# A change to a kernel

A Trainium2 kernel in raw Bass. Each change is traced through the code before it is run; then its result is given, and at the end why.

## The inputs

From the reference program:

~~~python
kernel_name = 'mk_flamingo_gated_d4_seqx_r8_7a48c4'
~~~

The reference program's inputs, by name, type and shape:

~~~text
x: float32 [8, 128, 128]
ctx_1024: float32 [8, 77, 128]
mask_Bx1xS2_ik0: int32 [8, 1, 77]
mask_Bx1xSxS2_ik1: int32 [8, 1, 128, 77]
g_xattn: float32 [4]
g_ffn: float32 [4]
L0_xattn_Wu: float32 [128, 32]
L0_xattn_Wv: float32 [128, 32]
L0_ffn_gate_w: float32 [8, 128]
L0_ffn_wg: float32 [8, 128, 176]
L0_ffn_wu: float32 [8, 128, 176]
L0_ffn_wd: float32 [8, 176, 128]
L0_ffn_swg: float32 [128, 352]
L0_ffn_swu: float32 [128, 352]
L0_ffn_swd: float32 [352, 128]
L1_xattn_Wq: float32 [128, 128]
L1_xattn_bq: float32 [128]
L1_ffn_ln_g: float32 [128]
L1_ffn_ln_b: float32 [128]
L1_ffn_router_w: float32 [128, 8]
L1_ffn_up_W: float32 [8, 128, 512]
L1_ffn_up_b: float32 [8, 512]
L1_ffn_down_W: float32 [8, 512, 128]
L1_ffn_down_b: float32 [8, 128]
L1_ffn_spec0_W: float32 [2, 512, 512]
L1_ffn_spec0_b: float32 [2, 512]
L1_ffn_ln0_g: float32 [2, 512]
L1_ffn_ln0_b: float32 [2, 512]
L1_ffn_spec1a_W: float32 [2, 512, 256]
L1_ffn_spec1a_b: float32 [2, 256]
L1_ffn_spec1b_W: float32 [2, 256, 512]
L1_ffn_spec1b_b: float32 [2, 512]
L1_ffn_ln1_g: float32 [2, 512]
L1_ffn_ln1_b: float32 [2, 512]
L1_ffn_spec2_W: float32 [2, 512, 512]
L1_ffn_spec2_b: float32 [2, 512]
L2_xattn_W: float32 [128, 256]
L2_xattn_b: float32 [128]
L2_ffn_w_gate: float32 [352, 128]
L2_ffn_w_up: float32 [352, 128]
L2_ffn_w_down: float32 [128, 352]
L3_xattn_Wq: float32 [8, 8]
L3_xattn_Wk: float32 [8, 8]
L3_xattn_Wv: float32 [8, 8]
L3_xattn_Wo: float32 [128, 128]
L3_xattn_bo: float32 [128]
L3_ffn_router_w: float32 [128, 8]
L3_ffn_router_b: float32 [8]
L3_ffn_w1: float32 [8, 128, 512]
L3_ffn_b1: float32 [8, 512]
L3_ffn_w2: float32 [8, 512, 128]
L3_ffn_b2: float32 [8, 128]
~~~

## The kernel

This version passes the check below. Parts that the changes do not touch are left out, as marked.

~~~python
import numpy as np
import concourse.bass as bass
from concourse import mybir
from contextlib import ExitStack
B, S, D = 8, 128, 128
T = B * S
KC = 77
NH, DK = 16, 8
R0 = 32
E = 8
HALF = 512
TH = HALF // S
# ... lines 13 to 22 left out
RING = (0, 1, 2, 3, 6, 7)
# ... lines 24 to 31 left out
def plan():
    areas = []
    at = dict(raw=0)
    def area(unit, kind, base, cols, rows=128):
        raw = at["raw"] if at["raw"] + cols <= RAWCOLS else 0
        at["raw"] = raw + cols
        areas.append(dict(unit=unit, kind=kind, base=base, cols=cols, rows=rows, raw=raw, n=len(areas)))
# ... lines 39 to 59 left out
        return dict(kind=kind, layer=layer, e=e, h=h, i=i, unit=unit, **more)
    def strips(unit, kinds=None):
        out = []
        for a in areas:
            if a["unit"] == unit and (kinds is None or a["kind"] in kinds):
                n = -(-a["cols"] // HALF)
                for k in range(n):
                    c0, c1 = a["cols"] * k // n, a["cols"] * (k + 1) // n
                    out.append(dict(kind="split", layer=None, unit=unit, area=a, c0=c0, c1=c1, last=k == n - 1))
        return out
# ... lines 70 to 75 stand in the diff
    for n in range(len(x) + 2):
        a = group("gate_up", 0, *x[n], TH) if n < len(x) else []
        b = group("turn0", 0, *x[n - 1], 3, buf=(n - 1) % 4) if 1 <= n <= len(x) else []
        c = group("down0", 0, *x[n - 2], 3, buf=(n - 2) % 4) if n >= 2 else []
# ... lines 80 to 87 left out
    def down_of(layer, e, h, buf):
        g = group("down", layer, e, h, 4, buf=buf)
        turned = [piece("wgt", layer, e, k, 0) for k in range(2)]
# ... lines 91 to 96 left out
    def with_weighing(order):
        out, seen, due = [], set(), []
        for s in order:
            out.append(s)
            if s["kind"] == "spread" or s["kind"] == "down" and s["i"] == 3:
# ... lines 102 to 104 left out
                seen.add(key)
            elif due and s["kind"] in JOBS:
                s = due.pop(0)
                out.append(piece("weigh", s["layer"], s["e"], s["h"], 0))
        return out + [piece("weigh", s["layer"], s["e"], s["h"], 0) for s in due]
# ... lines 110 to 116 stand in the diff
        nxt = up(e + 1, 0) if e + 1 < E else []
        if e + 1 >= E:
            new = []
        elif e % 4 == 2:
            new = strips(E0P + e + 1)
        elif e % 4 == 3:
            new = strips(E0P + e + 1, ("up", "down"))
# ... lines 124 to 152 left out
    for n in range(len(x) + 2):
        a = group("up", 3, *x[n], 4, buf=n % 4) if n < len(x) else []
        for m in a:
            m["hi"] = "act" if m["i"] % 2 == 0 else "dve"
# ... lines 157 to 164 stand in the diff
    n = dict(spread=0, weigh=0, job=0, act=0, dve=0, hid=0, down=0, norm=0, strip=0, add=0)
    readers, slot_free = [], []
    for layer in (0, 1, 3):
        for s in before[layer] + order[layer]:
# ... lines 169 to 215 left out
def program(nc, a, out):
# ... lines 217 to 219 left out
    BEFORE, ORDER, READERS, SLOT_FREE, AREAS = plan()
    NRING = len(RING)
# ... lines 222 to 225 left out
        u, kind = r["unit"], r["kind"]
# ... lines 227 to 234 left out
        layer, e = (1, u - E0P) if u < E0P + E else (3, u - E0P - E)
# ... lines 236 to 254 left out
    with ctx:
        def sb(name, shape, dt=fp32):
            return ctx.enter_context(nc.sbuf_tensor(name, shape, dt))
        def sem(name):
            return ctx.enter_context(nc.semaphore(name))
        X = sb("X", [128, B, D])
        XN = sb("XN", [128, B, D])
# ... lines 262 to 266 left out
        CT = sb("CT", [128, B * KC])
# ... lines 268 to 277 left out
        def over(name, i, shape):
            return nc.alloc_sbuf_tensor_at(name, shape, fp32, offset=hidden_at + i * hidden_bytes)
# ... lines 280 to 286 stand in the diff
        BDK = nc.alloc_sbuf_tensor_at("BDK", [128, 2, NH * KC], fp32, offset=turned_at)
# ... lines 288 to 324 left out
        RW1 = sb("RW1", [128, E])
# ... lines 326 to 341 left out
        RW3 = sb("RW3", [128, E])
# ... lines 343 to 364 left out
        PS = [ctx.enter_context(nc.psum_tensor(f"PS{i}", [128, HALF], fp32)) for i in range(8)]
        in_x, in_ctx, in_first, in_small = sem("in_x"), sem("in_ctx"), sem("in_first"), sem("in_small")
        in_rows = sem("in_rows")
        in_w2 = sem("in_w2")
        mask1_in, mask3_in = sem("mask1_in"), sem("mask3_in")
        loaded = [sem(f"loaded{r['n']}") for r in AREAS]
        pool_const, pool_step = sem("pool_const"), sem("pool_step")
        dve_step, act_step = sem("dve_step"), sem("act_step")
        const_copied = sem("const_copied")
        var_ready, rstd_ready, xn_ready = sem("var_ready"), sem("rstd_ready"), sem("xn_ready")
        xnt_full, xt_ready = sem("xnt_full"), sem("xt_ready")
        xth_ready, xtl_ready = sem("xth_ready"), sem("xtl_ready")
        ctxt_full, ct_ready = sem("ctxt_full"), sem("ct_ready")
        tg_ready = sem("tg_ready")
        a0_up, a0_upc, a0_s, a0_sub, a0_exp = sem("a0_up"), sem("a0_upc"), sem("a0_s"), sem("a0_sub"), sem("a0_exp")
        a0_pt, a0_ptc, a0_o = sem("a0_pt"), sem("a0_ptc"), sem("a0_o")
        q_full, q_ready = sem("q_full"), sem("q_ready")
        v1_ready, k3_full, k3_ready, v3_full, v3_ready = (sem("v1_ready"), sem("k3_full"), sem("k3_ready"),
                                                          sem("v3_full"), sem("v3_ready"))
        bd3_ready = sem("bd3_ready")
        bdk_ready, s_full, sub_done, exp_done = sem("bdk_ready"), sem("s_full"), sem("sub_done"), sem("exp_done")
        pt_full, pt_act, pt_dve, o_full, o_done = sem("pt_full"), sem("pt_act"), sem("pt_dve"), sem("o_full"), sem("o_done")
        ont_full, ont_ready, wo_full = sem("ont_full"), sem("ont_ready"), sem("wo_full")
        max_done = sem("max_done")
        csb_ready, a2_full = sem("csb_ready"), sem("a2_full")
        logit_full, dif_ready, gate_exp = sem("logit_full"), sem("dif_ready"), sem("gate_exp")
        wg_ready, wgs_ready = sem("wg_ready"), sem("wgs_ready")
        hi_done, lo_done = sem("hi_done"), sem("lo_done")
        y0_full, y0_copied, y_turned = sem("y0_full"), sem("y0_copied"), sem("y_turned")
        y_added, x_done = sem("y_added"), sem("x_done")
        act_high = sem("act_high")
        ring_full, act_freed, dve_freed = sem("ring_full"), sem("act_freed"), sem("dve_freed")
        split_done, down_full, down_free = sem("split_done"), sem("down_full"), sem("down_free")
        tvar_ready, trstd_ready, norm_done = sem("tvar_ready"), sem("trstd_ready"), sem("norm_done")
        wq_ready, wq_full, wq_copied, xq_ready = sem("wq_ready"), sem("wq_full"), sem("wq_copied"), sem("xq_ready")
        f2_up, f2_silu, f2_q, f2_t, f2_tc, f2_down = (sem("f2_up"), sem("f2_silu"), sem("f2_q"), sem("f2_t"),
                                                      sem("f2_tc"), sem("f2_down"))
        f2_used = sem("f2_used")
        row_ready, rowr_zero = sem("row_ready"), sem("rowr_zero")
        stored = sem("stored")
        def copied_out(g):
            return (pt_dve, g // NG + 1) if g % NG == NG - 1 else (pt_act, (NG - 1) * (g // NG) + g % NG + 1)
        def unit_used(eng, unit):
            if unit < E0P:
                eng.wait_ge(y0_full, 2)
            else:
                eng.wait_ge(down_full, max(s["down"] for layer in (1, 3) for s in ORDER[layer]
                                           if s["kind"] == "down" and s["unit"] == unit))
        def reader(j):
            name, n = READERS[j]
            return {"act": act_freed, "dve": dve_freed, "split": split_done}[name], n
        def weights(r, c0, c1, rows=None):
            rows = r["rows"] if rows is None else rows
            return WH[0:rows, r["base"] + c0:r["base"] + c1], WL[0:rows, r["base"] + c0:r["base"] + c1]
# ... lines 419 to 449 left out
        def _(sp):
            sp.dma_start(X[:, :, :], a["x"].rearrange("b p d -> p b d")).then_inc(in_x, 16)
# ... lines 452 to 454 left out
            for r in AREAS:
                if r["after_strip"]:
                    sp.wait_ge(lo_done, r["after_strip"])
                for c, n, src in area_loads(r):
# ... lines 459 to 461 left out
                    sp.dma_start(dst, src).then_inc(loaded[r["n"]], 16)
                if r["unit"] == 1 and r["kind"] == "down_rest":
                    for dst, src in SMALL:
                        sp.dma_start(dst, src).then_inc(in_small, 16)
                if r["unit"] == E0P and r["kind"] == "up":
                    for dst, src in LAYER2:
                        sp.dma_start(dst, src).then_inc(in_w2, 16)
                    sp.wait_ge(y0_full, 2)
                    for dst, src in ROWS:
                        sp.dma_start(dst, src).then_inc(in_rows, 16)
# ... lines 472 to 475 left out
            for h in range(2):
                sp.wait_ge(x_done, h + 1)
                sp.dma_start(out[TH * h:TH * h + TH].rearrange("b p d -> p b d"),
                             X[:, TH * h:TH * h + TH, :]).then_inc(stored, 16)
            sp.wait_ge(stored, 32)
        @block.gpsimd
        def _(pool):
            steps = [0]
            def step(ins):
                steps[0] += 1
                ins.then_inc(pool_step, 1)
                pool.wait_ge(pool_step, steps[0])
# ... lines 488 to 494 left out
            step(g.affine_select(out=HM[:, :], in_=HM[:, :], compare_op=ALU.is_ge, fill=0.0, base=0,
                                 pattern=[[-DK, NH]], channel_multiplier=1))
            g.affine_select(out=HM[:, :], in_=HM[:, :], compare_op=ALU.is_ge, fill=0.0, base=DK - 1,
                            pattern=[[DK, NH]], channel_multiplier=-1).then_inc(pool_const, 1)
            g.memset(MHALF[:, :], -0.5).then_inc(pool_const, 1)
            for e in range(E):
# ... lines 501 to 510 stand in the diff
# ... lines 511 to 514 left out
            def mixture(layer):
                for s in ORDER[layer]:
# ... lines 517 to 522 left out
                    elif s["kind"] == "weigh" and s["e"] > 0:
# ... lines 524 to 526 left out
                        if s["add"] > 1:
                            pool.wait_ge(y_added, s["add"] - 1)
                        g.tensor_tensor(y, y, YW[:, (d % 2) * HALF:(d % 2 + 1) * HALF], ALU.add).then_inc(y_added, 1)
# ... lines 530 to 532 left out
            def head_keys(layer, kt, some):
                first = 0 if layer == 1 else B
                for b in some:
                    b += first
                    if b >= 2:
                        pool.wait_ge(s_full, NG * (b - 1))
                    keys = kt[:, (b - first) * KC:(b - first + 1) * KC].rearrange("p (o k) -> p o k", o=1)
                    heads = HM[:, :].rearrange("p (h o) -> p h o", o=1)
# ... lines 541 to 547 stand in the diff
                                     base=-32 * k, pattern=[[-1, E]], channel_multiplier=1))
            prepare(0)
            g.memset(ROWr[:, :].bitcast(fp32), 0.0).then_inc(rowr_zero, 1)
            pool.wait_ge(in_ctx, 16)
# ... lines 552 to 575 stand in the diff
            s = nc.scalar
            for dst, src in FIRST:
# ... lines 578 to 585 stand in the diff
                        if affine:
                            last = s.activation(d, PS[6 + h][:, :], ACT.Identity, scale=LNG[:, 0:1], bias=LNG[:, 1:2])
                        else:
                            last = copy(d, PS[6 + h][:, :])
                        last.then_inc(ready, 1)
            def mixture(n, layer):
                for s_ in ORDER[layer]:
                    kind = s_["kind"]
                    if kind in ("split", "quantise", "down", "down0", "spec0", "spec1b", "weigh"):
                        continue
# ... lines 596 to 601 stand in the diff
                    if kind == "wgt":
                        act.wait_ge(ring_full, j + 1)
                        copy(WGT[:, h * HALF:(h + 1) * HALF], bank[0:96, :]).then_inc(act_freed, 1)
                    elif kind == "spread":
# ... lines 606 to 609 left out
                        copy(WB[:, (d % 2) * HALF:(d % 2 + 1) * HALF], bank[:, :]).then_inc(act_freed, 1)
                    elif kind == "gate_up":
# ... lines 612 to 615 left out
                        s.activation(G[:, k % 4, 0:2 * I0], bank[:, 0:2 * I0], ACT.Silu).then_inc(act_freed, 1)
                    elif kind == "turn0":
                        act.wait_ge(ring_full, j + 1)
                        rows = 128 if i < 2 else 2 * I0 - 256
                        copy(HID[s_["buf"]][0][0:rows, i * HALF:(i + 1) * HALF], bank[0:rows, :]).then_inc(act_high, 1)
# ... lines 621 to 658 left out
            for i in range(2):
                act.wait_ge(ctxt_full, i + 1)
                copy(CT[:, i * 4 * KC:(i + 1) * 4 * KC], PS[4 + i][:, 0:4 * KC]).then_inc(ct_ready, 1)
# ... lines 662 to 683 left out
            turned(2)
            act.wait_ge(in_small, SMALL_IN)
            for i in range(2):
# ... lines 687 to 693 stand in the diff
                copy(K3T[:, i * 4 * KC:(i + 1) * 4 * KC], PS[2 + i][:, 0:4 * KC]).then_inc(k3_ready, 1)
            for i in range(2):
                act.wait_ge(v3_full, i + 1)
                last = copy(V1[:, 4 * i:4 * i + 4, :].rearrange("k b (h d) -> k (b h) d", h=NH)[:, :, 0:DK],
# ... lines 698 to 704 left out
                last = copy(W2Q[0:k, 2 * I2 + c * D:2 * I2 + (c + 1) * D], PS[4][0:k, c * D:(c + 1) * D])
# ... lines 706 to 716 stand in the diff
                    copy(HQT[:, m:m + 2 * S], PS[4 + t % 2][:, 0:2 * S])
                    copy(HQT[0:I2 - 256, m + 2 * S:m + 3 * S], PS[4 + t % 2][0:I2 - 256, 2 * S:3 * S]).then_inc(f2_tc, 1)
            turned(6)
# ... lines 720 to 722 left out
            attention(B, float(D) ** -0.5)
# ... lines 724 to 730 stand in the diff
            v = nc.vector
            steps = [0]
            def step(ins):
                steps[0] += 1
                ins.then_inc(dve_step, 1)
            def settle():
                dve.wait_ge(dve_step, steps[0])
            def now(ins):
                step(ins)
                settle()
            def tg(i):
                return TG[:, i:i + 1]
            def stats(n, h, src):
                tiles = range(TH * h, TH * h + TH)
                for t in tiles:
                    step(v.bn_stats(ST[:, t, :], src[:, t, :]))
                settle()
                for t in tiles:
                    step(v.bn_aggr(MV[:, t, :], ST[:, t, :]))
                settle()
# ... lines 751 to 757 stand in the diff
            def norm(n, src, dst, arrive=None):
                for h in range(2):
                    if arrive:
                        arrive(h)
# ... lines 762 to 769 stand in the diff
            def high_part(s):
                r = s["area"]
                if s["strip"] == r["first"]:
# ... lines 773 to 782 left out
            def route(n, layer, part):
# ... lines 784 to 814 left out
                else:
# ... lines 816 to 822 left out
                    v.tensor_scalar(WG[:, :], rt(8), tg(4 + layer), None, ALU.mult).then_inc(wg_ready, 1)
# ... lines 824 to 832 left out
            def mixture(n, layer):
                late = []
                def weigh(s):
# ... lines 836 to 841 left out
                    else:
                        dst = YW[:, at]
                        if s["add"] > 2:
                            dve.wait_ge(y_added, s["add"] - 2)
                    db = DB1 if layer == 1 else DB3
                    v.scalar_tensor_tensor(dst, PS[4 + d % 2][:, :], db[:, e:e + 1], WB[:, at],
                                           ALU.add, ALU.mult).then_inc(down_free, 1)
                def tile_stats(s):
                    i = TH * s["h"] + s["i"]
                    bank = PS[RING[s["job"] % NRING]]
                    dve.wait_ge(ring_full, s["job"] + 1)
                    now(v.bn_stats(ST[:, i, :], bank[:, :]))
                    now(v.bn_aggr(MV[:, i, :], ST[:, i, :]))
                    v.tensor_scalar(VE[:, i:i + 1], MV[:, i, 1:2], EPS, None, ALU.add).then_inc(tvar_ready, 1)
                def tile_scale(s):
                    i = TH * s["h"] + s["i"]
                    bank = PS[RING[s["job"] % NRING]]
                    dve.wait_ge(trstd_ready, s["norm"])
                    v.tensor_scalar(SN[:, s["h"], s["i"] * F1:(s["i"] + 1) * F1], bank[:, :], MV[:, i, 0:1],
                                    RSTD[:, i:i + 1], ALU.subtract, ALU.mult).then_inc(dve_freed, 1)
                for s in ORDER[layer]:
                    kind, i, j = s["kind"], s.get("i"), s["job"]
                    h, e = s.get("h"), s.get("e")
                    ready, late = late, []
                    if kind == "split":
# ... lines 867 to 872 stand in the diff
                        bank = PS[RING[(j + 1) % NRING]]
                        k = s["dve"] - 1
                        dve.wait_ge(act_freed, s["act"])
                        dve.wait_ge(ring_full, j + 2)
                        t = TH * h + i
                        if e == 0:
                            parts = [(0, 2 * I0, tg(4))]
# ... lines 880 to 882 left out
                        for at, width, w in parts:
                            c = slice(at, at + width)
                            last = v.scalar_tensor_tensor(SN[:, h, i * 2 * I0 + at:i * 2 * I0 + at + width],
                                                          bank[:, c], w, G[:, k % 4, c], ALU.mult, ALU.mult)
                        last.then_inc(dve_freed, 1)
                    elif kind == "turn0":
                        bank = PS[RING[j % NRING]]
                        rows = 128 if i < 2 else 2 * I0 - 256
                        hi, lo = (m[0:rows, i * HALF:(i + 1) * HALF] for m in HID[s["buf"]])
                        dve.wait_ge(act_high, s["hid"])
                        v.tensor_tensor(lo, bank[0:rows, :], hi.bitcast(fp32), ALU.subtract).then_inc(split_done, 1)
                    elif kind in ("up", "spec1a", "spec2", "turn"):
                        hi, lo = (m[:, i * HALF:(i + 1) * HALF] for m in HID[s["buf"]])
# ... lines 896 to 900 left out
                    elif kind in ("spec0", "spec1b"):
                        tile_stats(s)
                        late = [s]
                        if i == TH - 1:
                            for m in ready:
                                tile_scale(m)
                            ready, late = [s], []
# ... lines 908 to 911 left out
            def stream(h):
                return X[:, TH * h:TH * h + TH, :].rearrange("p b d -> p (b d)")
            def summed(n):
                def arrive(h):
                    dve.wait_ge(y_turned, 2 * n + h + 1)
                    now(v.tensor_tensor(stream(h), PS[6 + h][:, :], stream(h), ALU.add))
                return arrive
            def gated(full, bank, gain):
                def arrive(h):
# ... lines 921 to 926 stand in the diff
                    return PS[g % 3][:, 0:GH * KC].rearrange("p (h k) -> p h k", h=GH)
                def peak(g):
                    dve.wait_ge(s_full, g + 1)
                    v.tensor_reduce(MX[:, (g % 4) * GH:(g % 4 + 1) * GH], bank(g), AX.X, ALU.max).then_inc(max_done, 1)
# ... lines 931 to 940 left out
                def weighted(b):
# ... lines 942 to 952 left out
                    v.tensor_tensor(dst.rearrange("p (h d) -> p h d", h=NH), o[:, :, 0:DK],
                                    rc[:, :].rearrange("p (h o) -> p h o", o=1).to_broadcast([128, NH, DK]),
                                    ALU.mult).then_inc(o_done, 1)
                    if layer == 1:
                        dve.wait_ge(o_done, b + 1)
                        step(v.tensor_tensor(X[:, t, :], X[:, t, :], TMP, ALU.add))
                for i in range(B * NG + WEIGH_LAG):
# ... lines 960 to 965 left out
                    if g0 <= g < g0 + B * NG and g % NG == NG - 1:
                        evacuate(g)
# ... lines 968 to 976 stand in the diff
            def quantise(src, n, parts=128, scratch=None):
# ... lines 978 to 1019 left out
            v.tensor_scalar(MB1[:, :], MI[:, :], 0.0, MASKED, ALU.is_equal, ALU.mult).then_inc(const_copied, 1)
# ... lines 1021 to 1047 left out
            norm(1, X, XN, weighted_values)
            low_of_xt(0)
            mixture(0, 0)
            norm(2, X, XN, summed(0))
# ... lines 1052 to 1066 stand in the diff
                                       WQK[:, m * DK:(m + 1) * DK].rearrange("p (o e) -> p o e", o=1).to_broadcast([128, NH, DK]),
                                       HM[:, :].rearrange("p (h o) -> p h o", o=1).to_broadcast([128, NH, DK]), ALU.mult)
            last.then_inc(bd3_ready, 1)
            now(v.tensor_reduce(CS[:, :], CT[:, :].rearrange("p (b k) -> p b k", b=B), AX.X, ALU.add))
            v.tensor_scalar(CSB.rearrange("p (b s) -> p b s", b=B),
                            CS[:, :].rearrange("p (b o) -> p b o", o=1).to_broadcast([128, B, S]), 1.0 / KC, None,
                            ALU.mult).then_inc(csb_ready, 1)
# ... lines 1074 to 1078 left out
            for h in range(2):
                dve.wait_ge(xn_ready, 6 * B + TH * (h + 1))
                quantise(XN[:, TH * h:TH * h + TH, :].rearrange("p b d -> p (b d)"), HALF)
                scaled_back(XQ[:, h * HALF:(h + 1) * HALF], HALF).then_inc(xq_ready, 1)
                dve.wait_ge(xq_ready, h + 1)
            def down_added(p):
                dve.wait_ge(f2_down, 2 * p + 2)
                for t in (2 * p, 2 * p + 1):
                    step(v.scalar_tensor_tensor(X[:, t, :], PS[6 + t % 2][:, 0:D], tg(6), X[:, t, :], ALU.mult, ALU.add))
                settle()
            for p in range(B // 2):
                for t in (2 * p, 2 * p + 1):
                    dve.wait_ge(f2_silu, t + 1)
                    m = t % 2
                    v.tensor_tensor(QD[:, m * I2:(m + 1) * I2], HG[:, m * I2:(m + 1) * I2], PS[2 * m + 1][:, 0:I2],
                                    ALU.mult).then_inc(f2_used, 1)
                dve.wait_ge(f2_used, 2 * p + 2)
# ... lines 1096 to 1099 left out
                if p == B // 4 + 1:
# ... lines 1101 to 1113 stand in the diff
                v.tensor_tensor(stream(h), PS[6 + h][:, :], stream(h), ALU.add).then_inc(x_done, 1)
        @block.tensor
        def _(pe):
# ... lines 1117 to 1122 left out
                return mm(o, l[1], r[0], False, stop)
# ... lines 1124 to 1138 stand in the diff
                        pe.wait_ge(xt_ready, 2 * k + t // TH + 1)
                    last = mm(PS[4][:, t * E:(t + 1) * E], XT[:, t * S:(t + 1) * S], w)
                last.then_inc(logit_full, 1)
            def mixture(n, layer, first_xtl):
                start = ORDER[layer][0]["job"]
                def ring(j):
                    if j >= NRING:
                        pe.wait_ge(*reader(j - NRING))
                    b = RING[j % NRING]
                    if j < start + NRING and b >= 6:
                        pe.wait_ge(xth_ready, first_xtl + b - 5)
                    return PS[b]
# ... lines 1151 to 1156 stand in the diff
                    def cols(pair, c0, n, p=128):
                        return tuple(m[0:p, c0:c0 + n] for m in pair)
                    def use(kind):
                        r = area_of(u, kind)
                        if i == 0:
                            pe.wait_ge(lo_done, r["ready"])
                        return r
                    if kind == "gate_up":
                        if i == 0:
                            pe.wait_ge(xtl_ready, first_xtl + h + 1)
# ... lines 1167 to 1170 left out
                    elif kind == "turn0":
                        rows = 128 if i < 2 else 2 * I0 - 256
                        if i == 0:
                            pe.wait_ge(dve_freed, max(m["dve"] for m in ORDER[0] if m["kind"] == "gate_up"
# ... lines 1175 to 1180 left out
                    elif kind == "down0":
# ... lines 1182 to 1187 left out
                        first, last = e == 0 and i == 0, e == E0P - 1 and i == 2
# ... lines 1189 to 1191 left out
                    elif kind == "up":
                        w = weights(use("up"), i * 128, (i + 1) * 128)
                        pe.wait_ge(xtl_ready, first_xtl + h + 1)
                        mm3(ring(j)[:, :], w, x, True, True).then_inc(ring_full, 1)
                    elif kind in ("spec1a", "spec2"):
# ... lines 1197 to 1199 left out
                        for f in range(4):
                            if i == 0:
                                pe.wait_ge(split_done, hidden_ready(u, h, ("up",), f))
# ... lines 1203 to 1205 left out
                    elif kind in ("spec0", "spec1b"):
                        r = use("inner")
                        if kind == "spec0":
                            src, buf, nf, at, row = "up", h, 4, 0, e // 4
                        else:
                            src, buf, nf, at, row = "spec1a", 2 + h, 2, 4 * F2, 2 + e // 4
# ... lines 1212 to 1215 left out
                        for f in range(nf):
                            if i == 0:
                                pe.wait_ge(split_done, hidden_ready(u, h, (src,), f))
# ... lines 1219 to 1221 left out
                    elif kind == "turn":
                        if i == 0:
                            pe.wait_ge(dve_freed, max(m["dve"] for m in ORDER[1] if m["kind"] in ("spec0", "spec1b")
# ... lines 1225 to 1264 left out
            def attention(first, mb):
# ... lines 1266 to 1285 left out
                def values(g):
                    b, t = g // NG, g // NG - first
                    pe.wait_ge(*copied_out(g))
                    if g % NG == 0 and t >= 2:
                        pe.wait_ge(o_done, b - 1)
# ... lines 1291 to 1317 left out
            for i in range(2):
                pe.wait_ge(ct_ready, i + 1)
                mm(PS[2 + i][0:R0, 0:4 * KC], Wv[:, :], CT[:, i * 4 * KC:(i + 1) * 4 * KC]).then_inc(a0_up, 1)
# ... lines 1321 to 1330 left out
            for b in range(B):
                pe.wait_ge(a0_ptc, b // 4 + 1)
# ... lines 1333 to 1338 stand in the diff
            pe.wait_ge(split_done, LAST0["hid"])
            turn_back(0)
            keep_clock(16)
            turn(2, *normed(2, XN))
# ... lines 1343 to 1345 left out
                mm(PS[i][:, :], WQ1[:, :], XT[:, i * HALF:(i + 1) * HALF]).then_inc(q_full, 1)
# ... lines 1347 to 1354 stand in the diff
            turn_back(1)
            pe.wait_ge(bd3_ready, 1)
            for i in range(2):
                mm(PS[2 + i][:, 0:4 * KC], BD3[:, 1, :], CT[:, i * 4 * KC:(i + 1) * 4 * KC]).then_inc(k3_full, 1)
# ... lines 1359 to 1387 left out
            turn(5, lambda i: XQ[:, i * D:(i + 1) * D], lambda i: pe.wait_ge(xq_ready, i // TH + 1))
            pe.wait_ge(wq_copied, 1)
            def up2(p):
                if p % 2 == 0:
                    pe.wait_ge(xt_ready, 10 + p // 2 + 1)
                for t in (2 * p, 2 * p + 1):
                    m = 2 * (t % 2)
                    if p >= 1:
                        pe.wait_ge(f2_used, t - 1)
# ... lines 1397 to 1399 left out
            for p in range(B // 2):
# ... lines 1401 to 1409 left out
                for t in (2 * p, 2 * p + 1):
                    pe.wait_ge(f2_tc, t + 1)
                    for c in range(3):
                        k = min(128, I2 - 128 * c)
                        at = 3 * S * (t % 2) + c * S
                        last = mm(PS[6 + t % 2][:, 0:D], HQT[0:k, at:at + S], W2Q[0:k, 2 * I2 + c * D:2 * I2 + (c + 1) * D], c == 0, c == 2)
                    last.then_inc(f2_down, 1)
            keep_clock(16)
            turn(6, *normed(7, XN))
            for i in range(2):
                pe.wait_ge(xt_ready, 12 + i + 1)
                mm(PS[i][:, :], BD3[:, 0, :], XT[:, i * HALF:(i + 1) * HALF]).then_inc(q_full, 1)
# ... lines 1422 to 1424 left out
            pe.wait_ge(o_done, 2 * B)
# ... lines 1426 to 1429 left out
            for b in range(B):
                pe.wait_ge(ont_ready, b // 4 + 1)
                o = PS[2 + b // 4][:, (b % 4) * D:(b % 4 + 1) * D]
                mm(o, ONT[:, b * S:(b + 1) * S], WO3[:, :], True, False)
# ... lines 1434 to 1447 stand in the diff
    cols = lambda m: c(np.moveaxis(m.reshape(m.shape[0], -1, 128), 2, 0).reshape(128, -1))
# ... lines 1449 to 1485 left out
~~~

## The check

Each version is built for the chip and then run in the instruction-level simulator with its race detector on. The run must end, and the outputs must be finite and agree with the reference within bounds. A version can fail by a data race, a semaphore race, a deadlock, NaN or inf, wrong values, a read of memory that it has not written, or a refusal by the build. The simulator fills memory that was never written with NaN and refuses most reads of bytes that still belong to an earlier tile. The race detector takes semaphore waits and drains, with what follows from them, as order. Queue order serves between TensorE's matmuls and transposes, except in the row-tile case below; on another engine it does not order a compute instruction's write after an earlier compute instruction's read, whatever the distance. It also counts as data races, when nothing orders them, two engines on one PSUM bank and 32-partition quadrant, reads included; two matmuls from different row tiles of one tiling mode into one bank and quadrant; and two Pool instructions in which different Q7 cores both read or both write the same 16 partitions, the cores being counted from each operand's start partition. A wait on an engine's compute instruction covers its earlier compute instructions. Most reads of SBUF or PSUM bytes last written under another tensor's name are refused, padding included.

## Change 1, to the kernel above

~~~diff
--- before.py
+++ after.py
@@ -70,6 +70,7 @@
     def group(kind, layer, e, h, n, **more):
         return [piece(kind, layer, e, h, i, **more) for i in range(n)]
     route = lambda: [dict(kind="route", part=k) for k in range(5)]
+    second = [dict(kind="second")]
     order = {0: [], 1: [], 3: []}
     before = {0: strips(0), 1: strips(E0P), 3: strips(E0P + E) + strips(E0P + E + 1)}
     x = [(p, h) for p in range(E0P) for h in range(2)]
@@ -110,7 +111,7 @@
     up = lambda e, h: group("up", 1, e, h, 4, buf=h + (2 if e % 4 == 3 else 0), hi="act")
     down = lambda e, h: down_of(1, e, h, h + 2)
     o = order[1]
-    o += up(0, 0)
+    o += up(0, 0) + second
     wq = [dict(kind="quantise", layer=1, i=i) for i in range(7)]
     for e in range(E):
         spec = lambda kind, h, n, **m: group(kind, 1, e, h, n, **m)
@@ -157,8 +158,8 @@
         c = down_of(3, *x[n - 2], (n - 2) % 4) if n >= 2 else []
         more = strips(E0P + E + n // 2 + 2) if n % 2 == 0 and n // 2 + 2 < E else []
         order[3] += weave(a, route()[1:] if n == 2 else [], c, more)
-        if n == 1:
-            order[3] += route()[0:1]
+        if n < 2:
+            order[3] += route()[0:1] if n else [dict(kind="second")]
     for layer in (1, 3):
         order[layer] = with_weighing(order[layer])
     spread_done = {}
@@ -280,7 +281,7 @@
         G = sb("G", [128, 4, HALF])
         turned_at = nc.sbuf_base
         SN = sb("SN", [128, 2, 4 * HALF])
-        XM = nc.alloc_sbuf_tensor_at("XM", [128, B, D], fp32, offset=turned_at)
+        XM = nc.alloc_sbuf_tensor_at("XM", [128, B, D], fp32, offset=turned_at + 4 * 2 * NH * KC)
         WGS = nc.alloc_sbuf_tensor_at("WGS", [128, B, 3 * 32], bf16, offset=ctx_at + 4 * 10 * B * E)
         WGT = sb("WGT", [3 * 32, T], bf16)
         PICK = sb("PICK", [3 * 32, E], bf16)
@@ -501,10 +502,11 @@
                 last = g.memset(REV[:, :, e:e + 1], float(E - e))
             last.then_inc(pool_const, 1)
             pool.wait_ge(pool_const, 6)
-            def rstd(n):
-                for h in range(2):
+            def rstd(*steps):
+                for k in steps:
+                    h = NORM_HALF[k]
                     c = slice(TH * h, TH * h + TH)
-                    pool.wait_ge(var_ready, 2 * n + h + 1)
+                    pool.wait_ge(var_ready, k + 1)
                     g.tensor_tensor(RSTD[:, c], VE[:, c], MHALF[:, c], ALU.pow).then_inc(rstd_ready, 1)
             def low_part(s):
                 r = s["area"]
@@ -541,7 +543,7 @@
                     g.tensor_tensor(BDK[:, b % 2, :].rearrange("p (h k) -> p h k", h=NH),
                                     keys.to_broadcast([128, NH, KC]), heads.to_broadcast([128, NH, KC]),
                                     ALU.mult).then_inc(bdk_ready, 1)
-            rstd(0)
+            rstd(0, 1)
             step(g.memset(PICK[:, :], 0.0))
             for k in range(3):
                 step(g.affine_select(out=PICK[:, :], in_=PICK[:, :], compare_op=ALU.not_equal, fill=1.0,
@@ -552,24 +554,25 @@
             step(g.memset(V1[:, :, :], 1.0))
             g.tensor_copy(V1[:, :, :].rearrange("k b (h d) -> k b h d", h=NH)[:, :, :, 0:DK],
                           CTX[:, :, :].rearrange("k b (h d) -> k b h d", h=NH)).then_inc(v1_ready, 1)
-            rstd(1)
+            rstd(2, 3)
             mixture(0)
             pool.wait_ge(ct_ready, 2)
-            rstd(2)
+            rstd(4, 5)
             head_keys(1, CT, range(2))
             prepare(1)
-            head_keys(1, CT, range(2, B))
-            rstd(3)
-            rstd(4)
+            head_keys(1, CT, range(2, B - 1))
+            rstd(6)
+            head_keys(1, CT, range(B - 1, B))
+            rstd(7, 8, 9)
             mixture(1)
-            rstd(5)
+            rstd(10, 11)
             prepare(3)
-            rstd(6)
+            rstd(12, 13)
             pool.wait_ge(k3_ready, 2)
             head_keys(3, K3T, range(2))
-            rstd(7)
+            rstd(14, 15)
             head_keys(3, K3T, range(2, B))
-            rstd(8)
+            rstd(16, 17)
             mixture(3)
         @block.scalar
         def _(act):
@@ -578,8 +581,8 @@
                 act.dma_start(dst, src).then_inc(in_first, 16)
             def copy(o, i):
                 return s.activation(o, i, ACT.Copy)
-            def turned(k, split=False, affine=False):
-                for h in range(2):
+            def turned(k, split=False, affine=False, halves=range(2)):
+                for h in halves:
                     act.wait_ge(xnt_full, 2 * k + h + 1)
                     c = slice(h * HALF, (h + 1) * HALF)
                     for d, ready in ((XT[:, c], xt_ready), (XTh[:, c], xth_ready))[0:1 + split]:
@@ -596,6 +599,9 @@
                     if kind == "route":
                         if s_["part"] == 0:
                             gate(n)
+                        continue
+                    if kind == "second":
+                        turned(3 if layer == 1 else 7, split=True, affine=layer == 1, halves=(1,))
                         continue
                     e, h, i, j = s_["e"], s_["h"], s_["i"], s_["job"]
                     bank = PS[RING[j % NRING]]
@@ -687,7 +693,7 @@
                 act.wait_ge(q_full, i + 1)
                 s.activation(QT[:, i * HALF:(i + 1) * HALF], PS[i][:, :], ACT.Identity, bias=BQ1[:, 0:1]).then_inc(q_ready, 1)
             attention(0, float(DK) ** -0.5)
-            turned(3, split=True, affine=True)
+            turned(3, split=True, affine=True, halves=(0,))
             mixture(1, 1)
             for i in range(2):
                 act.wait_ge(k3_full, i + 1)
@@ -706,11 +712,17 @@
             last.then_inc(wq_copied, 1)
             turned(4)
             turned(5)
-            for p in range(B // 2):
+            def silu(p):
                 for t in (2 * p, 2 * p + 1):
                     m = t % 2
                     act.wait_ge(f2_up, t + 1)
+                    if p >= 1:
+                        act.wait_ge(f2_used, t - 1)
                     s.activation(HG[:, m * I2:(m + 1) * I2], PS[2 * m][:, 0:I2], ACT.Silu).then_inc(f2_silu, 1)
+            silu(0)
+            for p in range(B // 2):
+                if p + 1 < B // 2:
+                    silu(p + 1)
                 for t in (2 * p, 2 * p + 1):
                     m = 3 * S * (t % 2)
                     act.wait_ge(f2_t, t + 1)
@@ -724,7 +736,7 @@
             for i in range(2):
                 act.wait_ge(ont_full, i + 1)
                 copy(ONT[:, i * HALF:(i + 1) * HALF], PS[i][:, :]).then_inc(ont_ready, 1)
-            turned(7, split=True)
+            turned(7, split=True, halves=(0,))
             mixture(2, 3)
         @block.vector
         def _(dve):
@@ -751,7 +763,7 @@
                 c = slice(TH * h, TH * h + TH)
                 v.tensor_scalar(VE[:, c], MV[:, c, 1], EPS, None, ALU.add).then_inc(var_ready, 1)
             def scaled(n, h, src, dst):
-                dve.wait_ge(rstd_ready, 2 * n + h + 1)
+                dve.wait_ge(rstd_ready, NORM_STEP[n, h] + 1)
                 for t in range(TH * h, TH * h + TH):
                     v.tensor_scalar(dst[:, t, :], src[:, t, :], MV[:, t, 0:1], RSTD[:, t:t + 1],
                                     ALU.subtract, ALU.mult).then_inc(xn_ready, 1)
@@ -762,8 +774,8 @@
                     stats(n, h, src)
                 for h in range(2):
                     scaled(n, h, src, dst)
-            def low_of_xt(n):
-                for h in range(2):
+            def low_of_xt(n, halves=range(2)):
+                for h in halves:
                     dve.wait_ge(xth_ready, 2 * n + h + 1)
                     c = slice(h * HALF, (h + 1) * HALF)
                     v.tensor_tensor(XTl[:, c], XT[:, c], XTh[:, c].bitcast(fp32), ALU.subtract).then_inc(xtl_ready, 1)
@@ -867,6 +879,8 @@
                         high_part(s)
                     elif kind == "route":
                         route(n, layer, s["part"])
+                    elif kind == "second":
+                        low_of_xt(n, (1,))
                     elif kind == "quantise":
                         quantise_weights(i)
                     elif kind == "gate_up":
@@ -921,6 +935,9 @@
                     dve.wait_ge(full, h + 1)
                     now(v.scalar_tensor_tensor(stream(h), PS[bank + h][:, :], gain, stream(h), ALU.mult, ALU.add))
                 return arrive
+            def stream_plus_norm(h):
+                xn = XN[:, TH * h:TH * h + TH, :].rearrange("p b d -> p (b d)")
+                return v.scalar_tensor_tensor(stream(h), xn, tg(5), stream(h), ALU.mult, ALU.add)
             def attention(first, layer):
                 g0 = first * NG
                 def bank(g):
@@ -968,9 +985,17 @@
                     g = g0 + i - WEIGH_LAG + 1
                     if g >= g0 and g % NG == NG - 1:
                         weighted(g // NG)
-                        if layer == 1 and g // NG - first == TH - 1:
+                        done = g // NG - first + 1
+                        if layer == 1 and done == TH:
                             settle()
                             stats(3, 0, X)
+                        if layer == 1 and done == TH + 1:
+                            scaled(3, 0, X, XN)
+                            dve.wait_ge(xn_ready, TH * (NORM_STEP[3, 0] + 1))
+                            stats(4, 0, XN)
+                        if layer == 1 and done == TH + 2:
+                            scaled(4, 0, XN, XM)
+                            step(stream_plus_norm(0))
                         if layer == 1 and g // NG - first < 4:
                             bias_row(g // NG - first)
                 settle()
@@ -1052,15 +1077,12 @@
             prepare(1)
             attention(0, 1)
             stats(3, 1, X)
-            for h in range(2):
-                scaled(3, h, X, XN)
-                dve.wait_ge(xn_ready, 3 * B + TH * (h + 1))
-                stats(4, h, XN)
-            for h in range(2):
-                scaled(4, h, XN, XM)
-            now(v.scalar_tensor_tensor(X[:, :, :].rearrange("p b d -> p (b d)"), XN[:, :, :].rearrange("p b d -> p (b d)"),
-                                       tg(5), X[:, :, :].rearrange("p b d -> p (b d)"), ALU.mult, ALU.add))
-            low_of_xt(1)
+            low_of_xt(1, (0,))
+            scaled(3, 1, X, XN)
+            dve.wait_ge(xn_ready, TH * (NORM_STEP[3, 1] + 1))
+            stats(4, 1, XN)
+            scaled(4, 1, XN, XM)
+            now(stream_plus_norm(1))
             mixture(1, 1)
             for m in range(3):
                 last = v.tensor_tensor(BD3[:, m, :].rearrange("p (h e) -> p h e", h=NH),
@@ -1101,13 +1123,13 @@
                     stats(7, 0, X)
                 scaled_back(HQ, 2 * I2).then_inc(f2_q, 1)
                 dve.wait_ge(f2_q, p + 1)
+            scaled(7, 0, X, XN)
             down_added(B // 2 - 1)
             stats(7, 1, X)
-            for h in range(2):
-                scaled(7, h, X, XN)
+            scaled(7, 1, X, XN)
             attention(B, 3)
             norm(8, X, XN, gated(wo_full, 2, tg(3)))
-            low_of_xt(2)
+            low_of_xt(2, (0,))
             mixture(2, 3)
             for h in range(2):
                 dve.wait_ge(y_turned, 4 + h + 1)
@@ -1124,15 +1146,15 @@
             def keep_clock(n):
                 for _ in range(n):
                     mm(PS[5][:, :], identb[:, :], MB1[:, 0:HALF])
-            def turn(k, src, ready):
-                for h in range(2):
+            def turn(k, src, ready, halves=range(2)):
+                for h in halves:
                     for t in range(TH):
                         i = TH * h + t
                         ready(i)
                         last = t_.transpose(PS[6 + h][:, t * S:(t + 1) * S], src(i), ident[:, :])
                     last.then_inc(xnt_full, 1)
             def normed(n, buf):
-                return lambda i: buf[:, i, :], lambda i: pe.wait_ge(xn_ready, n * B + i + 1)
+                return lambda i: buf[:, i, :], lambda i: pe.wait_ge(xn_ready, TH * NORM_STEP[n, i // TH] + i % TH + 1)
             def logits(n, w, k):
                 for t in range(B):
                     if t % TH == 0:
@@ -1151,6 +1173,11 @@
                 for s in ORDER[layer]:
                     kind = s["kind"]
                     if kind in ("split", "quantise", "route", "weigh"):
+                        continue
+                    if kind == "second":
+                        k, src, w = (3, normed(4, XM), RW1) if layer == 1 else (7, normed(8, XN), RW3)
+                        turn(k, *src, halves=(1,))
+                        logits(n, w[:, :], k)
                         continue
                     e, h, i, j, u = s["e"], s["h"], s["i"], s["job"], s["unit"]
                     x = (XTh[:, h * HALF:(h + 1) * HALF], XTl[:, h * HALF:(h + 1) * HALF])
@@ -1333,6 +1360,7 @@
                 last = mm(PS[b // 4][:, (b % 4) * D:(b % 4 + 1) * D], PT[:, b * S:(b + 1) * S], CTX[:, b, :])
                 if b % 4 == 3:
                     last.then_inc(a0_o, 1)
+            keep_clock(8)
             turn(1, *normed(1, XN))
             logits(0, GW0[:, :], 1)
             mixture(0, 0, 0)
@@ -1347,8 +1375,8 @@
             pe.wait_ge(v1_ready, 1)
             pe.wait_ge(q_ready, 2)
             attention(0, MB1)
-            turn(3, *normed(4, XM))
-            logits(1, RW1[:, :], 3)
+            pe.wait_ge(o_done, B - 1)
+            turn(3, *normed(4, XM), halves=(0,))
             mixture(1, 1, 2)
             pe.wait_ge(y_added, LAST1["add"])
             pe.wait_ge(act_freed, LAST1["act"])
@@ -1434,14 +1462,17 @@
                 last = mm(o, ones[:, :], BO3[:, :], False, True)
                 if b % 4 == 3:
                     last.then_inc(wo_full, 1)
-            turn(7, *normed(8, XN))
-            logits(2, RW3[:, :], 7)
+            keep_clock(8)
+            turn(7, *normed(8, XN), halves=(0,))
             mixture(2, 3, 4)
             pe.wait_ge(y_added, LAST3["add"])
             pe.wait_ge(act_freed, LAST3["act"])
             turn_back(2)
 GH = 4
 NG = NH // GH
+NORM_STEP = {(n, h): 2 * n + h for n in range(9) for h in range(2)}
+NORM_STEP.update({(3, 0): 6, (4, 0): 7, (3, 1): 8, (4, 1): 9})
+NORM_HALF = {k: h for (n, h), k in NORM_STEP.items()}
 TURN_LAG, EVAC_LAG, VALUE_LAG, WEIGH_LAG = 3, 3, 5, 7
 def layouts(x):
     c = np.ascontiguousarray
~~~

### Trace

1. Hunks in order.
- Plan: a `second` item follows `up(0, 0)` in layer 1 and the first group in layer 3.
- `XM` moves up by 4*2*NH*KC = 9856 bytes inside the `SN` area.
- Pool: `rstd` takes step numbers; step 6 sits before the last `head_keys` batch, steps 7 to 9 after it.
- ACT: `turned` takes halves, half 1 moves into `second`; `silu` runs one pair ahead, with a new wait on `f2_used`.
- DVE: `scaled` and `low_of_xt` are reindexed; norms 3 and 4 of half 0 move into attention; `stream_plus_norm` is split by half; `scaled(7, 0)` moves earlier.
- PE: half turns, `second` (turn into PS[7], logits into PS[4]), extra `keep_clock(8)` into PS[5], `o_done >= B - 1`.
- Constants: `NORM_STEP`, `NORM_HALF`.

2. Space of `XM`. `SN` holds 2*4*512*4 = 16384 bytes. `BDK` takes 2*1232*4 = 9856 bytes and `XM` 8*128*4 = 4096, ending at 13952. `XM` is now clear of `BDK`, which is needed because DVE writes `XM` half 0 while attention still reads `BDK`. PE reads `XM` half 1 in `second`. DVE writes to `SN` wait for `ring_full` of later PE jobs. The overlap closes.

3. Norm steps. Steps 0 to 5 are norms 0 to 2, each with four `xn_ready` increments, giving 24. Then (3,0) brings 28, (4,0) 32, (3,1) 36, (4,1) 40, and norm 5 starts at step 10. `normed(4, XM)` waits for 4*7+1..4 = 29..32 on half 0 and 37..40 on half 1. DVE waits 4*(6+1) = 28 before `stats(4, 0, XN)` and 36 before `stats(4, 1, XN)`. Pool waits for `var_ready` k+1 in the same sequence. The counts agree.

4. Can Pool and DVE block each other inside attention? `stats(3, 0, X)` comes after b=3, at loop i = 15+6 = 21. `rstd(6)` comes after keys b=6, which need `s_full` 20. DVE waits for `rstd_ready` 7 at i = 25. Keys b=7 need `s_full` 24, with no DVE step beyond that point required. At i = 29 DVE waits for `rstd_ready` 8, when the keys of b=7 have been produced. No cycle appears here.

5. PSUM at the end of attention. PE waits `o_done >= 7`, so batches 0 to 6 are finished, while b=7 may still be read by DVE. The output-bank lines are left out. The turn into PS[7] in `second` waits for `xn_ready` 37, which follows all of attention on DVE through `stats(3, 1, X)`. That turn is ordered.

6. Ring banks of the first layer 1 jobs. PE runs `up(0, 0)` first, four jobs, and only then `second`. `ring(j)` has: `if j < start + NRING and b >= 6: pe.wait_ge(xth_ready, first_xtl + b - 5)`. With `first_xtl` = 2, bank 6 needs `xth_ready` 3 and bank 7 needs 4. Where do these come from? ACT gives 3 in `turned(3, ..., halves=(0,))`. It gives 4 only inside `second`, after `act.wait_ge(xnt_full, 8)`, and `xnt_full` 8 comes from PE's `turn(k, *src, halves=(1,))`, issued after the four `up` jobs. If one of those four has bank 7, PE waits for itself.

7. Which bank does `start` have? `n` is initialised once before `for layer in (0, 1, 3)`, and `ring_full` waits use `j + 1` across layers, so job numbers run on. A `gate_up` takes two jobs: DVE reads `RING[(j + 1) % NRING]` and waits `ring_full` at `j + 2`. A `turn0` takes one. `down0` accumulates from its first unit to its last (`first, last = e == 0 ..., e == E0P - 1 ...`), outside the ring as far as printed. Each (p, h) then uses 4*2+3 = 11 jobs, and a unit 22.

8. `E0P` is on a left-out line. Unit 0 is weighted by the single `tg(4)`, so it looks like a shared pair. The other units have `parts` of their own and E = 8 routed experts, two per unit because the hidden width is `2 * I0`. That suggests 1+4 = 5 units, so 110 jobs. 110 mod 6 = 2, and the four `up` jobs 110 to 113 take RING[2..5] = banks 2, 3, 6, 7. Job 112 passes at `xth_ready` 3. Job 113 needs `xth_ready` 4. A padding of the job count in lines 169 to 215 would change this; none is printed.

9. Does the old order avoid it? `turn(3, ...)` made both halves before `mixture`, and ACT's `turned(3)` copied both before its own `mixture`, so value 4 arrived without PE passing a job. The change removes exactly that. Layer 3 has the same form with value 6; its start cannot be counted from the printed lines.

10. The other queues at that point: ACT's `up` handling needs `ring_full` for the job in question before it reaches `second`, so it also stands behind job 113. DVE's `low_of_xt(2 - 1, (1,))` for `second` waits for `xth_ready` 4 too. Nothing else increments `xth_ready`.

11. Remaining places. `silu(p + 1)` overwrites the `HG` half of pair p; the new `f2_used >= t - 1` covers the DVE reader, for t=2 value 1. PE's sequence around `up2` is left out, so its place relative to `f2_tc` cannot be checked. `keep_clock(8)` before `turn(1)` follows `a0_ptc` waits; the one before `turn(7)` follows `o_done` 16. `stream_plus_norm(0)` touches tiles 0 to 3, already added, and later attention adds touch tiles 4 to 7. `logits` in `second` writes PS[4] before the mixture's down groups on PE's queue.

12. Weighing. Norm counts, `XM` and attention order close. The open fault is the wait for bank 7 by a job ahead of the turn that feeds it. With 110 earlier jobs it holds on every schedule; it rests on the inferred unit count and on no padding. The forecast is a deadlock at the fourth `up` job of layer 1.

Verdict before the run: it deadlocks (chance of passing: 40 in 100).

### Result

The version deadlocked.

~~~text
DeadlockException: Deadlock detected!
simulate(): machine quiescent with 70 timeline(s) still parked — deadlock:
  core 0 I-1011: parked on SemWait { wait: SyncWait { sync_type: semaphore, id: 225, ant_name: Some("ring_full"), wait_mode: sem_ge_imm, wait_value: Some(114), wait_reg: None }, receive_overhead_ns: 8 }
  core 0 I-146: parked on SemWait { wait: SyncWait { sync_type: semaphore, id: 218, ant_name: Some("lo_done"), wait_mode: sem_ge_imm, wait_value: Some(27), wait_reg: None }, receive_overhead_ns: 0 }
  core 0 I-2840: parked on SemWait { wait: SyncWait { sync_type: semaphore, id: 226, ant_name: Some("act_freed"), wait_mode: sem_ge_imm, wait_value: Some(44), wait_reg: None }, receive_overhead_ns: 7 }
[cut]
~~~

## Trying a fix

Steps 6 to 8 found it. `ring_full` 114 is job 113, the fourth `up` job from 110, on bank 7; it needs `xth_ready` 4 from the later `second`. A repair must place `second` ahead of the first bank 7 job, by job count, in layers 1 and 3.

~~~diff
--- before.py
+++ after.py
@@ -167,4 +167,10 @@
     readers, slot_free = [], []
     for layer in (0, 1, 3):
+        items = order[layer]
+        ups = (RING.index(7) - n["job"]) % len(RING)
+        if layer and ups < 4:
+            move = next(s for s in items if s["kind"] == "second")
+            items.remove(move)
+            items.insert([k for k, s in enumerate(items) if s["kind"] == "up"][ups], move)
         for s in before[layer] + order[layer]:
             k = s["kind"]
~~~

With 110 earlier jobs, `ups` is 3, so all queues meet `second` between jobs 112 and 113, and value 4 of `xth_ready` arrives before bank 7 is reused. Layer 3 follows the same rule. The patch relies on `n["job"]` likely being the running job count on left-out lines. The deadlock may have hidden a fault in the `silu` lookahead or the moved `XM`, which keeps the chance moderate. Chance of passing: 66 in 100.

The patched version failed with a data race.

~~~text
PsumBankConflict: PSUM bank conflict (core 0): DVE READ(PS6) and the earlier PE WRITE(PS6) both use PSUM bank 6, partitions 0-31, and nothing orders them: the earlier instruction is PE instruction #2191 and engine DVE is only synchronized with PE instructions through #2172. Two engines may not access one 2048-byte PSUM bank within the same 32-partition quadrant at the same time, reads included and whether or not their bytes overlap (here partitions 0-127 on PE and 0-127 on DVE): the bank is one single-ported RAM per partition and the hardware does not arbitrate. On trn2 the NEFF runs to completion and NRT reports TRAINIUM_NC_ERROR_TYPE_PSUM_COLLISION (NRT_EXEC_COMPLETED_WITH_ERR, code 1004), a colliding read can return corrupted data and a colliding Activation or DVE write is mostly dropped; measured for every pairing of a PE write, an Activation read or write and a DVE read or write in one block, clean across quadrants and across banks. Order the two with a semaphore wait, or put them on different banks. (neuron-cc's scheduler fences such pairs, in a pass concourse does not run; Til
~~~

### A second try, on top of the first

The deadlock is gone; the run now reaches a race that it hid. DVE reads PS6 after PE write #2191, ordered only through #2172. The change puts `scaled(7, 0, X, XN)` before `down_added(B // 2 - 1)`, which reads `PS[6 + t % 2]`, so bank 6 for t=6. `turn(6, *normed(7, XN))` writes `PS[6 + h]` and waits for half 0 only on `xn_ready`, now raised before that read. The numbers fit: the last down matmul, then sixteen of `keep_clock(16)`, then the third transpose, 19 on. Half 1 is safe, since `scaled(7, 1, X, XN)` follows the read. PE must wait for DVE past `down_added`; `stats(7, 1, X)` supplies `var_ready` 16, for step 15. That wait keeps the early scaling, which moving it back would undo.

~~~diff
--- before.py
+++ after.py
@@ -1450,4 +1450,5 @@
                     last.then_inc(f2_down, 1)
             keep_clock(16)
+            pe.wait_ge(var_ready, NORM_STEP[7, 1] + 1)
             turn(6, *normed(7, XN))
             for i in range(2):
~~~

`stats(7, 1, X)` raises `var_ready` to 16 after `down_added` has settled, so both reads of banks 6 and 7 come before any transpose of `turn(6)`. DVE needs only `f2_down` 8 to get there, which PE has already issued, so no cycle arises. The remaining risk is the part of the run after this point: layer 3 attention and the placement of `second` there, neither yet confirmed by a complete run. Chance of passing: 80 in 100.

The patched version passed the check.

The run confirms both patches together, not on a chip. They cure the faults. Half 0's transposes give up overlap with `stats(7, 1, X)`, more order than the bank needs. The first cause's "must place" is too strong: another bank order would serve. "All queues" means PE, ACT and DVE. "DVE needs only `f2_down` 8" omits `rstd_ready` 15 in `scaled(7, 0, X, XN)`. `n["job"]` was guessed from left-out lines; layer 3's move was not tested alone.

## Why change 1 failed

The deciding rule comes from the code: a wait whose increment sits behind it in a cycle is never met. Before the change `turn(3, *normed(4, XM))` made both halves before `mixture`, so the value for bank 7 depended on no job of the layer. Moving `second` ahead of that job removes the cycle rather than silencing the check. A chip would hang too (not run), since the semaphores are the same.

The second fault has its own rule, stated in the Trainium skill's page on PSUM: PE must not write a bank and quadrant while DVE reads it, and the hardware does not arbitrate. Before the change the normalisation of half 0 stood after `down_added(B // 2 - 1)` and `stats(7, 1, X)`, so its increments told PE that the banks had been read. Moved up, they no longer say so. The new wait on `var_ready` says it again.

The trace in hindsight. Steps 6 to 8 decided it: bank 7 needs a value that only `second` raises, and the fourth `up` job has bank 7. The five units in step 8 were inferred ("That suggests 1+4 = 5 units"), and the absence of padding rested on left-out lines. The reported 114 = 113 + 1 fits both.

Step 9 left layer 3's start open. The patched version passed with a placement that follows the job count there, so it does not show whether the failing version would have stopped in layer 3 too.

Step 1 notes "`scaled(7, 0)` moves earlier", but no later step tests what its increments used to tell PE about DVE's reads in `down_added`. That was the second fault, which showed once the deadlock was gone.

To carry over. When work that raises a semaphore moves behind the first jobs of a bank ring, number those jobs with the count carried over from earlier layers, and check that none takes a bank whose wait needs the moved work. When such work moves earlier instead, check which reads and writes its increments used to cover.
